# A change to a kernel

A Trainium2 kernel in raw Bass. Each change is traced through the code before it is run; then its result is given, and at the end why.

## The inputs

The reference program's inputs, by name, type and shape:

~~~text
x: float32 [6250, 128]
src: int32 [206250]
dst: int32 [206250]
edge_attr_128: float32 [206250, 128]
edge_attr_4: float32 [206250, 4]
edge_attr_8: float32 [206250, 8]
L0_gnn_W_l: float32 [128, 128]
L0_gnn_b_l: float32 [128]
L0_gnn_W_r: float32 [128, 128]
L0_gnn_b_r: float32 [128]
L0_gnn_W_e: float32 [128, 128]
L0_gnn_att: float32 [8, 16]
L0_gnn_b_att: float32 [128]
L0_gnn_W1: float32 [128, 512]
L0_gnn_b1: float32 [512]
L0_gnn_W2: float32 [512, 128]
L0_gnn_b2: float32 [128]
L0_gnn_g1: float32 [128]
L0_gnn_be1: float32 [128]
L0_gnn_g2: float32 [128]
L0_gnn_be2: float32 [128]
L1_gnn_W1_0e: float32 [32, 64]
L1_gnn_W1_1o: float32 [32, 64]
L1_gnn_W_mlp1: float32 [8, 64]
L1_gnn_W_mlp2: float32 [64, 64]
L1_gnn_Wp_00: float32 [64, 32]
L1_gnn_Wp_01: float32 [64, 32]
L1_gnn_Wp_10: float32 [64, 32]
L1_gnn_Wp_11: float32 [64, 32]
L1_gnn_W2_0e: float32 [64, 32]
L1_gnn_W2_1o: float32 [64, 32]
~~~

## The kernel

This version passes the check below. Parts that the changes do not touch are left out, as marked.

~~~python
import numpy as np
from contextlib import ExitStack
import concourse.bass as bass
from concourse import mybir
F32 = mybir.dt.float32
BF16 = mybir.dt.bfloat16
I32 = mybir.dt.int32
ALU = mybir.AluOpType
ACT = mybir.ActivationFunctionType
P = 128
N, E, D, H = 6250, 206250, 128, 8
O = D // H
# ... lines 13 to 15 left out
MUL, RADIAL, HID = 32, 8, 64
V3 = 3 * MUL
TG = 4
GE = TG * P
G = -(-E // GE)
T = G * TG
E_PAD = G * GE
# ... lines 23 to 28 left out
PARTS = 3
NARROW = P // PARTS
U = 8
# ... lines 32 to 36 left out
SELF_SCALE = MIX_C / float(np.sqrt(MUL))
FEAT_SCALE = 1.0 / float(np.sqrt(MUL))
CONV_SCALE = MIX_S / float(np.sqrt(2 * MUL) * np.sqrt(32.0) * np.sqrt(2.0))
CONV_SCALE_B = CONV_SCALE / float(np.sqrt(3.0))
class Step:
    def __init__(self, at, i=0, stride=U):
        self.at, self.i, self.stride = at, i, stride
    def back(self, n):
        return Step(self.at - n, self.i, self.stride)
# ... lines 46 to 48 left out
    def uses(self, n=1, by=1):
        base = (self.at // n + 1) * by
        return base if isinstance(self.i, int) else self.i * (self.stride // n * by) + base
    def slot(self, n):
        return self.at % n
def at_least(eng, sem, value):
    if not isinstance(value, int) or value > 0:
        eng.wait_ge(sem, value)
def steps(eng, total, peel, unroll, tail, body, last=0):
# ... lines 58 to 70 left out
B = 12
SPAN = 2 * B
# ... lines 73 to 79 left out
    at = []
# ... lines 81 to 92 left out
class Ring:
    def __init__(self, nc, ctx, q):
        self.q = q
        self.idx = ctx.enter_context(nc.sbuf_tensor("ring_idx", [P, 2, B * TG], I32))
        self.rows = ctx.enter_context(nc.sbuf_tensor("ring_rows", [P, SPAN, TG, D], F32))
# ... lines 98 to 103 left out
    def gather(self, pool, k):
# ... lines 105 to 109 left out
        for t in range(TG):
            pool.indirect_dma_start(self.rows[:, b, t, :], None, self.q["xl"][:, :],
# ... lines 112 to 116 left out
class Ahead:
    def __init__(self, nc, ctx, sb, q, attn_acc):
        self.q = q
        self.resid = attn_acc[:, :, :, :].rearrange("p t h o -> p t (h o)")[:, :, 0:D]
        self.acc = ctx.enter_context(nc.sbuf_tensor("c_acc_conv", [P, BLOCKS, 2 * D], F32))
        self.edge4 = sb["xT"][:, 0:T * 4].rearrange("p (t c) -> p t c", c=4)
        self.idx = [ctx.enter_context(nc.sbuf_tensor(f"ahead_idx{b}", [P, TG], I32)) for b in range(CONV_ND)]
        self.radial = ctx.enter_context(nc.sbuf_tensor("ahead_radial", [2 * RADIAL, CONV_ND, GE // 2], F32))
        self.rows = ctx.enter_context(nc.sbuf_tensor("ahead_rows", [P, U, TG, D], F32))
# ... lines 126 to 134 left out
    def load_radial(self, eng, k):
        for half in range(2):
            eng.dma_start(self.radial[half * RADIAL:(half + 1) * RADIAL, k.slot(CONV_ND), :],
                          self.q["radialT"][:, bass.ds(k.index(GE, half * (GE // 2)), GE // 2)]).then_inc(self.radial_loaded[k.slot(CONV_ND)], 16)
    def gather(self, pool, k):
# ... lines 140 to 142 left out
        for t in range(TG):
            pool.indirect_dma_start(self.rows[:, k.slot(U), t, :], None, self.q["feat"][:, :],
# ... lines 145 to 166 left out
def set_up(nc, sb, q, out, acc, ring):
    with ExitStack() as ctx:
        def tile(name, shape, dt=F32):
            return ctx.enter_context(nc.sbuf_tensor("set_" + name, shape, dt))
# ... lines 171 to 177 left out
        ROW_SLOTS = 5
        rows = tile("rows", [P, ROW_SLOTS, NB, D])
# ... lines 180 to 185 left out
        last_all, same = tile("last_all", [H, T], I32), tile("same", [H, 2, G + 1])
# ... lines 187 to 209 left out
        later = [(sb["W1"][:, :], q["L0_gnn_W1"]),
# ... lines 211 to 214 left out
                 (sb["Wp"][:, :, :], q["Wp"].rearrange("p (a n) -> p a n", a=2))]
        later += [(sb[name][:, :], q[name]) for name in ("mlp1", "mlp2", "W_feat", "W_convA", "W_convB")]
        assert len(later) == LATER
        with nc.Block() as block:
            @block.sync
            def _(sp):
                sp.dma_start(sb["W_l"][:, :], q["L0_gnn_W_l"]).then_inc(weights_loaded, 16)
                sp.dma_start(sb["b_l"][:, :], in_each("L0_gnn_b_l")).then_inc(weights_loaded, 16)
                for c, loaded in enumerate(x_loaded):
                    cols = slice(CHUNKS[c] * BN, CHUNKS[c + 1] * BN)
# ... lines 225 to 227 left out
                for n in range(BATCHES):
                    sp.wait_ge(rows_ready, n + 1)
                    sp.dma_start(nodes("xl", n), rows[:, n % ROW_SLOTS, :, :]).then_inc(xl_stored[n % ROW_SLOTS], 16)
# ... lines 231 to 255 left out
            def _(dve):
# ... lines 257 to 263 left out
                dve.tensor_copy(sb["row"][:, :], p_i[:, :])
                dve.wait_ge(weights_loaded, 64)
                for n in range(BATCHES):
                    dve.wait_ge(xl_projected, n + 1)
                    at_least(dve, xl_stored[n % ROW_SLOTS], n // ROW_SLOTS * 16)
                    nc.vector.tensor_tensor(rows[:, n % ROW_SLOTS, :, :], proj[:, n % 8, :].rearrange("p (t f) -> p t f", f=D), bc(sb["b_l"][:, :], 1, NB), ALU.add).then_inc(rows_ready, 1)
        with nc.Block() as block:
            @block.sync
            def _(sp):
                sp.dma_start(lines[:, :], q["dst_lines"]).then_inc(lines_loaded, 16)
                sp.dma_start(group_base[:, :], q["group_base"]).then_inc(lines_loaded, 16)
                for to, of in consts:
                    sp.dma_start(to, of).then_inc(consts_loaded, 16)
# ... lines 277 to 279 left out
                for to, of in later:
                    sp.dma_start(to, of).then_inc(ring.later_loaded, 16)
# ... lines 282 to 303 left out
            def _(act):
                for n in range(BATCHES + 1):
                    if n < BATCHES:
                        act.wait_ge(biased_ready, n + 1)
                        at_least(act, parts_stored[n % SLOTS], n // SLOTS * 16)
                        nc.scalar.activation(parts[:, n % SLOTS, :, 0, :], proj[:, n % 8, :].rearrange("p (t f) -> p t f", f=D), ACT.Copy).then_inc(high_ready, 1)
                    if n:
                        g = n - 1
                        act.wait_ge(rest_ready, g + 1)
                        nc.scalar.activation(parts[:, g % SLOTS, :, 1, :], proj[:, g % 8, :].rearrange("p (t f) -> p t f", f=D), ACT.Copy).then_inc(mid_ready, 1)
            @block.vector
            def _(dve):
# ... lines 316 to 337 left out
                dve.tensor_scalar(limit_sb[:, :], limit_sb[:, :], 2 * BIG, -BIG, ALU.mult, ALU.add).then_inc(limits_ready, 1)
# ... lines 339 to 354 left out
                dve.tensor_tensor(sb["csel"][:, :], same[:, 0, 0:G], same[:, 1, 0:G], ALU.mult).then_inc(selects, 1)
                short = [(0, FIRST)] + [(sum(SIZES[:n]), sum(SIZES[:n + 1])) for n in range(len(SIZES) - len(LAST), len(SIZES))]
                for lo, hi in short:
                    dve.tensor_tensor(sb["dsel"][:, lo:hi][:, ::-1], same[:, 0, lo:hi], same[:, 1, lo + 1:hi + 1], ALU.mult).then_inc(selects, 1)
                def by_block(ap):
                    return ap.rearrange("p (s j) -> p s j", j=B)
                dve.tensor_tensor(by_block(sb["dsel"][:, FIRST:SHORT])[:, :, ::-1], by_block(same[:, 0, FIRST:SHORT]), by_block(same[:, 1, FIRST + 1:SHORT + 1]), ALU.mult).then_inc(selects, 1)
# ... lines 362 to 364 left out
                dve.tensor_scalar(sb["csel"][:, :], sb["csel"][:, :], 2 * BIG, -BIG, ALU.mult, ALU.add)
                dve.tensor_scalar(sb["dsel"][:, :], sb["dsel"][:, :], 2 * BIG, -BIG, ALU.mult, ALU.add)
        return used
def attention(nc, sb, q, out, acc, ring):
    with ExitStack() as ctx:
        def tile(name, shape, dt=F32):
            return ctx.enter_context(nc.sbuf_tensor("attn_" + name, shape, dt))
        def bank(name, shape):
            return ctx.enter_context(nc.psum_tensor("attn_" + name, shape, F32))
        def sem(name):
            return ctx.enter_context(nc.semaphore("attn_" + name))
        U = SPAN
        NX = U
        ND = 4
        HX = H * OX
        ENDS, CHAIN, DROPS, FACTORS = TG * ROWS, TG * ROWS + 2 * B, TG * ROWS + 4 * B, TG * ROWS + 4 * B + H
        idx, xl_rows, idx_loaded, rows_gathered = ring.idx, ring.rows, ring.idx_loaded, ring.gathered
        attrT = sb["xT"][:, 0:ND * GE].rearrange("p (b e) -> p b e", b=ND)
        xr_win = tile("xr_win", [P, ND, TG, PARTS, D], BF16)
        rel = tile("rel", [P, ND, GE], BF16)
        limit = tile("limit", [ROWS, 2, GE + 1])
        onehot = tile("onehot", [P, 2, TG, P])
        far = tile("far", [P, TG, P])
        onehotT = tile("onehotT", [P, 2, GE], BF16)
        fifth = tile("fifth", [P, 2, GE])
        logits = tile("logits", [P, 2, TG, ROWS])
        top = tile("top", [ROWS, GE])
# ... lines 392 to 400 left out
        pre_ps = bank("pre_ps", [P, 2, GE])
        logit_ps = bank("logit_ps", [P, 2, GE])
        turn_ps = bank("turn_ps", [P, 2, GE])
        sums_ps = bank("sums_ps", [P, 2, GE])
# ... lines 405 to 423 left out
        def _(sp):
            def run(wins):
                rows = NARROW * PARTS if wins == 1 else P
                rel_line = q["rel_group"] if wins == 1 else q["rel_tile"]
                def body(k, live):
# ... lines 429 to 432 left out
                    sp.dma_start(rel[0:rows, b, :], rel_line[bass.ds(k.index(GE), GE)].rearrange("(a n) -> a n", a=1)
                                 .partition_broadcast(rows).rearrange("p a n -> p (a n)")).then_inc(rel_loaded[b], 16)
                    sp.dma_start(attrT[:, b, :], q["attrT"][:, bass.ds(k.index(GE), GE)]).then_inc(attr_xr_loaded[b], 16)
                    for w in range(wins):
                        base = sp.value_load(sb["tile_base"][0:1, bass.ds(k.index(TG, w), 1)], min_val=0, max_val=N)
                        if wins == 1:
                            sp.dma_start(xr_win[0:rows, b, 0, 0, :], q["xr_parts"][bass.ds(base, NARROW), :].rearrange("n (c f) -> (n c) f", c=PARTS)).then_inc(attr_xr_loaded[b], 16)
                        else:
                            sp.dma_start(xr_win[:, b, w, :, :], q["xr_parts"][bass.ds(base, rows), :].rearrange("n (c f) -> n c f", c=PARTS)).then_inc(attr_xr_loaded[b], 16)
# ... lines 442 to 448 left out
                    sp.dma_start(limit[j * H:(j + 1) * H, s.slot(2), :], q["limit"][bass.ds(k.index(GE), GE + 1)].rearrange("(a n) -> a n", a=1)
# ... lines 450 to 466 left out
        def _(pe):
            ident = sb["ident"]
            pe.wait_ge(zeroed, 4)
            def run(wins):
                def body(k, live):
# ... lines 472 to 483 left out
                    if live(1):
# ... lines 485 to 491 left out
                        for t in range(TG):
                            cols = slice(t * P, (t + 1) * P)
                            if wins == 1:
                                rows = NARROW * PARTS
                                last = nc.tensor.matmul(pre_ps[:, g.slot(2), cols], onehotT[0:rows, g.slot(2), cols], xr_win[0:rows, b, 0, 0, :], start=False, stop=t == TG - 1)
# ... lines 497 to 500 left out
                    for g in messages(k, 1, live):
# ... lines 502 to 504 left out
                        for t in range(TG):
                            to = sums_ps[:, g.slot(2), 0:HX] if wins == 1 else sums_ps[:, t // 2, t % 2 * 256:t % 2 * 256 + HX]
                            last = nc.tensor.matmul(to, onehot[:, g.slot(2), t, :], msg[:, g.slot(2), t, :, :].rearrange("p h o -> p (h o)"),
                                                    start=wins > 1 or t == 0, stop=wins > 1 or t == TG - 1)
                        last.then_inc(sums_ready, 1)
                    if closing(k, 5, live):
                        s, n, _ = closing(k, 5, live)
                        pe.wait_ge(max_steps, s.index(MS, M_RIGHT))
                        to = turn_ps[0:n * H, s.slot(2), CHAIN:CHAIN + 2 * B].rearrange("p (a j) -> p a j", a=2)
                        nc.tensor.matmul(to[:, 0, 0:n], heads_of[:, 0:n * H], left[:, s.slot(2), B - n:B], start=True, stop=True)
                        nc.tensor.matmul(to[:, 1, 0:n], heads_of[:, 0:n * H], right[:, B - n + 1:B + 1], start=True, stop=True).then_inc(max_turns, 1)
# ... lines 516 to 525 left out
        def _(act):
            def body(k, live):
# ... lines 528 to 535 left out
                if live(1):
# ... lines 537 to 539 left out
                    nc.scalar.activation(fifth[:, g.slot(2), :], pre_ps[:, g.slot(2), :], ACT.Copy, scale=0.2).then_inc(fifth_ready, 1)
# ... lines 541 to 549 left out
        def _(dve):
# ... lines 551 to 557 left out
            def run(wins):
                rows, row = (NARROW * PARTS, sb["window_row"]) if wins == 1 else (P, sb["row"])
                def body(k, live):
                    if live(0):
                        dve.wait_ge(rel_loaded[k.slot(ND)], k.uses(ND, 16))
                        at_least(dve, pre_ready, k.back(2).uses())
                        nc.vector.tensor_scalar(onehotT[0:rows, k.slot(2), :], rel[0:rows, k.slot(ND), :], row[0:rows, :], None, ALU.is_equal).then_inc(onehotT_ready, 1)
# ... lines 565 to 569 left out
                    for n in messages(k, 2 if wins == 1 else 1, live):
# ... lines 571 to 574 left out
                        if j == 0:
                            old = acc[:, bass.ds(block_of[0], 1), :, :].rearrange("p b h o -> p (b h) o")
                            nc.vector.tensor_tensor(old, old, bc(turn_ps[:, s.slot(2), FACTORS:FACTORS + H], 2, OX), ALU.mult).then_inc(factored, 1)
                            dve.wait_ge(factored, s.uses())
                        dve.wait_ge(sums_ready, n.uses())
                        for w in range(wins):
                            if w:
                                dve.wait_ge(acc_steps, first + 2 * w)
                            for part in range(2):
                                to = acc[:, bass.ds(block_of[w] + part, 1), :, :].rearrange("p b h o -> p (b h o)")
                                sums = sums_ps[:, n.slot(2), 0:HX] if wins == 1 else sums_ps[:, w // 2, w % 2 * 256:w % 2 * 256 + HX]
                                nc.vector.scalar_tensor_tensor(out=to, in0=sums, scalar=sb["pass_on" if part else "keep"][:, bass.ds(n.index(TG, w), 1)], in1=to,
                                                               op0=ALU.mult, op1=ALU.add).then_inc(acc_steps, 1)
                    if live(2):
# ... lines 589 to 591 left out
                        nc.vector.tensor_tensor(here, here, bc(sb["att"][:, :], 1, TG), ALU.mult).then_inc(weighed_ready, 1)
                    if closing(k, 7, live):
# ... lines 594 to 599 left out
                        nc.vector.tensor_scalar(drop_row[:, :], sb["iota"][0:H, :], sb["first_pos"][:, bass.ds(g.back(n - 1).index(), 1)], drop[:, :],
                                                ALU.is_equal, ALU.mult).then_inc(max_steps, 1)
                    if closing(k, 6, live):
# ... lines 603 to 606 left out
                        nc.vector.tensor_tensor(picked[0:R, :, 0:n], chain, bc(group_of[0:R, 0:n], 1, 2), ALU.mult).then_inc(max_steps, 1)
# ... lines 608 to 610 left out
                        nc.vector.tensor_tensor_scan(turn_ps[0:R, b, :], limit[0:R, b, 0:GE], logit_ps[0:R, b, :],
                                                     carry[0:R, 0:1], ALU.min, ALU.max).then_inc(max_steps, 1)
                        dve.wait_ge(max_steps, s.index(MS, M_CARRIED))
                        nc.vector.tensor_tensor_scan(top[0:R, ::-1], limit[0:R, b, GE:0:-1], turn_ps[0:R, b, ::-1],
# ... lines 615 to 626 left out
                    if closing(k, 4, live):
# ... lines 628 to 632 left out
                        nc.vector.tensor_tensor_scan(turn_ps[0:R, b, :], limit[0:R, b, 0:GE], logit_ps[0:R, b, :],
# ... lines 634 to 636 left out
                        nc.vector.tensor_tensor_scan(top[0:R, ::-1], limit[0:R, b, GE:0:-1], turn_ps[0:R, b, ::-1],
                                                     -BIG, ALU.min, ALU.max).then_inc(max_steps, 1)
                        dve.wait_ge(max_steps, s.index(MS, M_LOCAL))
                        nc.vector.tensor_tensor(ends[0:R, :, 0:n], bc(group_of[0:R, 0:n], 1, 2), bc(top[0:R, 0:GE:GE - 1], 2, n), ALU.mult).then_inc(max_steps, 1)
                    for g in messages(k, 0, live):
# ... lines 642 to 645 left out
                        to = msg[:, g.slot(2), :, :, :]
                        weights = turn_ps[:, s.slot(2), 0:TG * ROWS].rearrange("p (t r) -> p t r", t=TG)[:, :, j * H:(j + 1) * H]
                        nc.vector.tensor_copy(to[:, :, :, O], weights)
                        nc.vector.tensor_tensor(to[:, :, :, 0:O], xl_rows[:, g.slot(NX), :, :].rearrange("p t (h o) -> p t h o", o=O),
                                                bc(weights, 3, O), ALU.mult).then_inc(msg_ready, 1)
# ... lines 651 to 666 left out
def update_nodes(nc, sb, q, out, acc, done_with, ahead):
    with ExitStack() as ctx:
        def tile(name, shape, dt=F32):
            return ctx.enter_context(nc.sbuf_tensor("upd_" + name, shape, dt))
        def bank(name, shape):
            return ctx.enter_context(nc.psum_tensor("upd_" + name, shape, F32))
        def sem(name):
            return ctx.enter_context(nc.semaphore("upd_" + name))
# ... lines 675 to 686 left out
        hT_ps = bank("hT_ps", [P, BN])
        x2T_ps = bank("x2T_ps", [P, BN])
        hidden_ps = bank("hidden_ps", [P, 2, BN])
        ffn_ps = bank("ffn_ps", [P, NB, D])
        table_ps = bank("table_ps", [P, NB, 2 * D])
# ... lines 692 to 738 left out
        def _(pool):
# ... lines 740 to 744 left out
            def body(k, live):
# ... lines 746 to 749 left out
                if live(1):
# ... lines 751 to 753 left out
                    to = h_bias[:, g.slot(2), :, :]
                    nc.gpsimd.tensor_tensor(to, h[:, g.slot(2), :, :], bc(node_row("g1"), 1, NB), ALU.mult).then_inc(h_scaled, 1)
                    pool.wait_ge(h_scaled, g.uses())
                    nc.gpsimd.tensor_tensor(to, to, bc(shift[:, :], 1, NB), ALU.add).then_inc(h_bias_ready, 1)
                if live(0):
                    rows = x_rows[:, k.slot(4), :, :]
                    pool.wait_ge(x_loaded[k.slot(4)], k.uses(4, 16))
                    at_least(pool, h_ready, k.back(2).uses())
                    nc.gpsimd.tensor_tensor(x_bias[:, k.slot(2), :, :], rows, bc(node_row("b_att"), 1, NB), ALU.add).then_inc(x_bias_ready, 1)
                    pool.wait_ge(x_bias_ready, k.uses())
                    nc.gpsimd.tensor_tensor(rows, rows, bc(node_row("be2"), 1, NB), ALU.add).then_inc(x_be2_ready, 1)
# ... lines 765 to 809 left out
        def _(act):
            nc.scalar.activation(ahead.acc[:, 0:BLOCKS - LENT, :].rearrange("p t f -> p (t f)"), sb["iota"][:, 0:1].broadcast_to([P, (BLOCKS - LENT) * 2 * D]), ACT.Copy, scale=0.0)
            def body(k, live):
# ... lines 813 to 818 left out
                if live(3):
# ... lines 820 to 822 left out
                    nc.scalar.activation(x2T[:, :], x2T_ps[:, :], ACT.Copy).then_inc(x2T_ready, 1)
# ... lines 824 to 827 left out
                if live(3):
# ... lines 829 to 831 left out
                    nc.scalar.activation(feat[:, g.slot(2), :, :], table_ps[:, :, 0:D], ACT.Copy, scale=FEAT_SCALE).then_inc(feat_ready, 1)
            steps(act, BATCHES, PN, UN, LAGS, body)
        @block.vector
        def _(dve):
# ... lines 836 to 857 left out
            def normalise(norm, to, of, g):
                dve.wait_ge(norm.rstd_ready, g.uses())
                for t in range(NB):
                    last = nc.vector.tensor_scalar(to[:, t, :], of[:, t, :], norm.moments[:, t, 0:1], norm.rstd[:, t:t + 1], ALU.subtract, ALU.mult)
                return last
            dve.tensor_scalar(sb["W_convA"][:, :], sb["W_convA"][:, :], CONV_SCALE, None, ALU.mult)
            dve.tensor_scalar(sb["W_convB"][0:3 * MUL, :], sb["W_convB"][0:3 * MUL, :], CONV_SCALE, None, ALU.mult)
            dve.tensor_scalar(sb["W_convB"][3 * MUL:P, :], sb["W_convB"][3 * MUL:P, :], CONV_SCALE_B, None, ALU.mult)
# ... lines 866 to 869 left out
            def body(k, live):
                o, z = k.back(2), k.back(3)
                hs, vs = Chain(h_links, k.index(H_LINKS)), Chain(v_links, o.index(V_LINKS))
                h_k, v_o = h[:, k.slot(2), :, :], v[:, o.slot(2), :, :]
                if live(0):
                    here = acc[:, bass.ds(k.index(NB), NB), :, :].rearrange("p t h o -> p (t h) o")[:, :, 0:O]
                    hs.wait()
                    at_least(dve, h_ready, k.back(1).uses())
                    hs.link(nc.vector.tensor_tensor(y[:, :, :].rearrange("p t (h o) -> p (t h) o", o=O), here,
                                                    bc(den[:, 1, bass.ds(k.index(NB), NB), :].rearrange("p t h -> p (t h)"), 2, O), ALU.mult))
                if live(2):
                    dve.wait_ge(ffn_ready, o.uses())
                    dve.wait_ge(h_bias_ready, o.uses())
                    at_least(dve, x2_ready, o.back(2).uses())
                    vs.wait()
                    vs.link(nc.vector.tensor_tensor(v_o, ffn_ps[:, :, :], h_bias[:, o.slot(2), :, :], ALU.add))
                if live(0):
                    dve.wait_ge(x_bias_ready, k.uses())
                    hs.wait()
                    hs.link(nc.vector.tensor_tensor(y[:, :, :], y[:, :, :], x_bias[:, k.slot(2), :, :], ALU.add))
                if live(2):
                    measure(vs, norm_v, v_o)
                if live(0):
                    measure(hs, norm_h, y)
                if live(2):
                    aggregate(vs, norm_v)
                if live(0):
                    aggregate(hs, norm_h)
                if live(2):
                    spread(vs, norm_v)
                if live(0):
                    spread(hs, norm_h)
                if live(3):
                    at_least(dve, self_ready, z.back(2).uses())
                    normalise(norm_x2, x2[:, z.slot(2), :, :], v[:, z.slot(2), :, :], z).then_inc(x2_ready, 1)
                if live(2):
                    vs.link(normalise(norm_v, v_o, v_o, o))
                if live(0):
                    at_least(dve, h_turned, k.back(2).uses())
                    at_least(dve, h_bias_ready, k.back(2).uses())
                    normalise(norm_h, h_k, y, k).then_inc(h_ready, 1)
                if live(2):
                    vs.wait()
                    vs.link(nc.vector.tensor_tensor(v_o, v_o, bc(node_row("g2"), 1, NB), ALU.mult))
                if live(2):
                    dve.wait_ge(x_be2_ready, o.uses())
                    vs.wait()
                    vs.link(nc.vector.tensor_tensor(v_o, v_o, x_rows[:, o.slot(4), :, :], ALU.add))
                if live(2):
                    measure(vs, norm_x2, v_o)
                if live(4):
                    g = k.back(4)
                    dve.wait_ge(feat_ready, g.uses())
                    nc.vector.scalar_tensor_tensor(out=resid[:, bass.ds(g.index(NB), NB), :], in0=table_ps[:, :, D:2 * D], scalar=SELF_SCALE,
                                                   in1=x2[:, g.slot(2), :, :], op0=ALU.mult, op1=ALU.add).then_inc(self_ready, 1)
                if live(2):
                    at_least(dve, x2_ready, o.back(1).uses())
                    aggregate(vs, norm_x2)
                    spread(vs, norm_x2)
            steps(dve, BATCHES, PN, UN, LAGS, body)
def convolution(nc, sb, q, out, ahead):
    with ExitStack() as ctx:
        def tile(name, shape, dt=F32):
            return ctx.enter_context(nc.sbuf_tensor("conv_" + name, shape, dt))
        def bank(name, shape):
            return ctx.enter_context(nc.psum_tensor("conv_" + name, shape, F32))
        def sem(name):
            return ctx.enter_context(nc.semaphore("conv_" + name))
        NX = 8
        ND = CONV_ND
        HE = GE // 2
        DX = 2 * D
        acc, rows, radial, edge4 = ahead.acc, ahead.rows, ahead.radial, ahead.edge4
        idx_loaded, radial_loaded, rows_gathered, edge4_loaded = ahead.idx_loaded, ahead.radial_loaded, ahead.rows_gathered, ahead.edge4_loaded
        onehot = tile("onehot", [P, 2, TG, P])
        hid1 = tile("hid1", [2 * HID, 2, HE])
        hid2 = tile("hid2", [2 * HID, 2, HE])
        scaled = tile("scaled", [P, 2, TG, 2 * MUL])
        dots = tile("dots", [P, TG, 3, MUL])
        dot = tile("dot", [P, 2, TG, MUL])
        scal = tile("scal", [P, TG, MUL])
        vals = tile("vals", [P, 2, TG, DX])
        hid1_ps = bank("hid1_ps", [2 * HID, GE])
        hid2_ps = bank("hid2_ps", [2 * HID, GE])
        w_ps = bank("w_ps", [P, 2, TG, D])
        sums_ps = bank("sums_ps", [P, 2, GE])
        zeroed = sem("zeroed")
        onehot_ready, hid1_ready, gelu1_ready, hid2_ready, gelu2_ready = sem("onehot_ready"), sem("hid1_ready"), sem("gelu1_ready"), sem("hid2_ready"), sem("gelu2_ready")
        w_ready, scaled_ready, products, vals_ready = sem("w_ready"), sem("scaled_ready"), sem("products"), sem("vals_ready")
        sums_ready, acc_steps = sem("sums_ready"), sem("acc_steps")
        TAIL = 5
        PRODUCTS = 5
        block = ctx.enter_context(nc.Block())
        @block.sync
        def _(sp):
            def body(k, live):
                if not live(0) or (isinstance(k.i, int) and k.at < ND):
                    return
                at_least(sp, rows_gathered[k.back(ND).slot(NX)], k.back(ND).uses(NX, 16 * TG))
                ahead.load_idx(sp, k)
                at_least(sp, hid1_ready, k.back(ND).uses())
                ahead.load_radial(sp, k)
            steps(sp, G, PEEL, U, 0, body)
        @block.gpsimd
        def _(pool):
            def body(k, live):
                if not live(0) or (isinstance(k.i, int) and k.at < AHEAD):
                    return
                if not isinstance(k.i, int) or k.at >= NX:
                    pool.wait_ge(vals_ready, k.back(NX).uses())
                    pool.sem_inc(ahead.pool_turn, 1)
                ahead.gather(pool, k)
            steps(pool, G, PEEL, U, 0, body)
        @block.tensor
        def _(pe):
            def run(wins):
                def body(k, live):
                    if live(4):
                        g = k.back(4)
                        pe.wait_ge(vals_ready, g.uses())
                        pe.wait_ge(onehot_ready, g.uses())
                        at_least(pe, acc_steps, g.back(2 if wins == 1 else 1).uses(1, 2 * wins))
                        for t in range(TG):
                            to = sums_ps[:, g.slot(2), 0:DX] if wins == 1 else sums_ps[:, t // 2, t % 2 * DX:(t % 2 + 1) * DX]
                            last = nc.tensor.matmul(to, onehot[:, g.slot(2), t, :], vals[:, g.slot(2), t, :], start=wins > 1 or t == 0, stop=wins > 1 or t == TG - 1)
                        last.then_inc(sums_ready, 1)
                    if live(2):
                        g = k.back(2)
# ... lines 998 to 1004 stand in the diff
                        pe.wait_ge(gelu1_ready, g.uses())
                        at_least(pe, gelu2_ready, g.back(1).uses())
                        nc.tensor.matmul(hid2_ps[:, 0:HE], sb["mlp2"][:, :], hid1[:, g.slot(2), :], start=True, stop=True).then_inc(hid2_ready, 1)
                    if live(0):
                        pe.wait_ge(radial_loaded[k.slot(ND)], k.uses(ND, 32))
                        at_least(pe, gelu1_ready, k.back(1).uses())
                        nc.tensor.matmul(hid1_ps[:, 0:HE], sb["mlp1"][:, :], radial[:, k.slot(ND), :], start=True, stop=True).then_inc(hid1_ready, 1)
                steps(pe, G, PEEL, U, TAIL, body)
            by_width(pe, sb["narrow"], run)
        @block.scalar
        def _(act):
            act.wait_ge(edge4_loaded, 16)
            def body(k, live):
                if live(2):
                    g = k.back(2)
                    act.wait_ge(w_ready, g.uses())
                    at_least(act, vals_ready, g.back(2).uses())
                    for t in range(TG):
                        nc.scalar.activation(scaled[:, g.slot(2), t, :], w_ps[:, g.slot(2), t, 0:2 * MUL], ACT.Copy,
                                             scale=edge4[:, bass.ds(g.index(TG, t), 1), 0:1].rearrange("p t c -> p (t c)")).then_inc(scaled_ready, 1)
                if live(1):
                    g = k.back(1)
                    act.wait_ge(hid2_ready, g.uses())
                    at_least(act, w_ready, g.back(2).uses())
                    nc.scalar.activation(hid2[:, g.slot(2), :], hid2_ps[:, 0:HE], ACT.Gelu_apprx_tanh, scale=1.0 / float(np.sqrt(HID))).then_inc(gelu2_ready, 1)
                if live(0):
                    act.wait_ge(hid1_ready, k.uses())
                    at_least(act, hid2_ready, k.back(2).uses())
                    nc.scalar.activation(hid1[:, k.slot(2), :], hid1_ps[:, 0:HE], ACT.Gelu_apprx_tanh, scale=1.0 / float(np.sqrt(RADIAL))).then_inc(gelu1_ready, 1)
            steps(act, G, PEEL, U, TAIL, body)
        @block.vector
        def _(dve):
            dve.memset(acc[:, BLOCKS - LENT:BLOCKS, :], 0.0).then_inc(zeroed, 1)
            dve.wait_ge(zeroed, 1)
            dve.wait_ge(edge4_loaded, 16)
            def run(wins):
                def body(k, live):
                    if live(3):
                        g = k.back(3)
                        at_least(dve, sums_ready, g.back(2).uses())
                        for t in range(TG):
                            last = nc.vector.tensor_scalar(onehot[:, g.slot(2), t, :], sb["iota"][:, :], sb["dst_pos"][:, bass.ds(g.index(TG, t), 1)], None, ALU.is_equal)
                        last.then_inc(onehot_ready, 1)
                    if live(5):
                        g = k.back(5)
                        first = g.index(2 * wins)
                        for w in range(wins):
                            at = dve.value_load(sb["tile_block"][0:1, bass.ds(g.index(TG, w), 1)], min_val=0, max_val=BLOCKS - 2)
                            here, beyond = acc[:, bass.ds(at, 1), :].rearrange("p b f -> p (b f)"), acc[:, bass.ds(at + 1, 1), :].rearrange("p b f -> p (b f)")
                            sums = sums_ps[:, g.slot(2), 0:DX] if wins == 1 else sums_ps[:, w // 2, w % 2 * DX:(w % 2 + 1) * DX]
                            tile_at = bass.ds(g.index(TG, w), 1)
                            if w == 0:
                                dve.wait_ge(sums_ready, g.uses())
                            at_least(dve, acc_steps, first + 2 * w if w else first)
                            nc.vector.scalar_tensor_tensor(out=here, in0=sums, scalar=sb["keep"][:, tile_at], in1=here,
                                                           op0=ALU.mult, op1=ALU.add).then_inc(acc_steps, 1)
                            nc.vector.scalar_tensor_tensor(out=beyond, in0=sums, scalar=sb["pass_on"][:, tile_at], in1=beyond,
                                                           op0=ALU.mult, op1=ALU.add).then_inc(acc_steps, 1)
                    if live(3):
                        g = k.back(3)
                        s = g.slot(2)
                        r = rows[:, g.slot(NX), :, :]
                        e0 = r[:, :, 0:MUL]
                        e1 = r[:, :, MUL:D].rearrange("p t (c w) -> p t c w", c=3)
                        a1 = bc(edge4[:, bass.ds(g.index(TG), TG), 1:4], 3, MUL)
                        to, w = vals[:, s, :, :], w_ps[:, s, :, :]
                        at_least(dve, vals_ready, g.back(1).uses())
                        dve.wait_ge(rows_gathered[g.slot(NX)], g.uses(NX, 16 * TG))
                        nc.vector.tensor_tensor(dots[:, :, :, :], e1, a1, ALU.mult).then_inc(products, 1)
                        dve.wait_ge(scaled_ready, g.uses(1, TG))
                        nc.vector.tensor_tensor(scal[:, :, :], w[:, :, 2 * MUL:3 * MUL], e0, ALU.mult).then_inc(products, 1)
                        dve.wait_ge(products, g.index(PRODUCTS, 1))
                        nc.vector.tensor_tensor(dot[:, 0, :, :], dots[:, :, 0, :], dots[:, :, 1, :], ALU.add).then_inc(products, 1)
                        nc.vector.tensor_tensor(to[:, :, 0:MUL], scaled[:, s, :, 0:MUL], e0, ALU.mult)
                        dve.wait_ge(products, g.index(PRODUCTS, 3))
                        nc.vector.tensor_tensor(dot[:, 1, :, :], dot[:, 0, :, :], dots[:, :, 2, :], ALU.add).then_inc(products, 1)
                        nc.vector.tensor_tensor(to[:, :, MUL:D].rearrange("p t (c w) -> p t c w", c=3), e1, bc(scaled[:, s, :, MUL:2 * MUL], 2, 3), ALU.mult)
                        nc.vector.tensor_tensor(to[:, :, D:D + V3].rearrange("p t (c w) -> p t c w", c=3), bc(scal[:, :, :], 2, 3), a1, ALU.mult).then_inc(products, 1)
                        dve.wait_ge(products, g.index(PRODUCTS, 4))
                        nc.vector.tensor_tensor(to[:, :, D + V3:DX], dot[:, 1, :, :], w[:, :, 3 * MUL:4 * MUL], ALU.mult).then_inc(vals_ready, 1)
                steps(dve, G, PEEL, U, TAIL, body)
            by_width(dve, sb["narrow"], run)
def finish_nodes(nc, sb, q, out, ahead):
    with ExitStack() as ctx:
        def tile(name, shape, dt=F32):
            return ctx.enter_context(nc.sbuf_tensor("fin_" + name, shape, dt))
        def bank(name, shape):
            return ctx.enter_context(nc.psum_tensor("fin_" + name, shape, F32))
        def sem(name):
            return ctx.enter_context(nc.semaphore("fin_" + name))
        FULL = N // (NB * P)
        REST = N - FULL * NB * P
        USED = FULL + 1
        UN = 2
        PN = USED % UN + 2 * UN
        sumT_ps = bank("sumT_ps", [P, 2, NB, P])
        conv_ps = bank("conv_ps", [P, 2, NB, D])
        sumT = tile("sumT", [P, 2, 2, NB, P])
        v = tile("v", [P, 2, NB, D])
        done = tile("done", [P, 2, NB, D])
        stats = tile("stats", [P, NB, 6])
        moments = tile("moments", [P, NB, 2])
        spread = tile("spread", [P, NB])
        rstd = tile("rstd", [P, NB])
        turned, turn_copied, aggregate_turn = sem("turned"), sem("turn_copied"), sem("aggregate_turn")
        conv_ready, v_ready, spread_ready, rstd_ready = sem("conv_ready"), sem("v_ready"), sem("spread_ready"), sem("rstd_ready")
        done_ready, chain = sem("done_ready"), sem("chain")
        stored = [sem(f"stored{b}") for b in range(2)]
        block = ctx.enter_context(nc.Block())
        acc, resid = ahead.acc, ahead.resid
        @block.tensor
        def _(pe):
            def conv(n):
                pe.wait_ge(turn_copied, n + 1)
                at_least(pe, v_ready, n - 1)
                for t in range(NB):
                    nc.tensor.matmul(conv_ps[:, n % 2, t, :], sumT[:, n % 2, 0, t, :], sb["W_convA"][:, :], start=True, stop=False)
                    last = nc.tensor.matmul(conv_ps[:, n % 2, t, :], sumT[:, n % 2, 1, t, :], sb["W_convB"][:, :], start=False, stop=True)
                last.then_inc(conv_ready, 1)
            for n in range(USED):
                at_least(pe, turn_copied, n)
                for part in range(2):
                    for t in range(NB):
                        last = nc.tensor.transpose(sumT_ps[:, part, t, :], acc[:, n * NB + t, part * D:(part + 1) * D], sb["ident"][:, :])
                last.then_inc(turned, 1)
                if n:
                    conv(n - 1)
            conv(USED - 1)
        @block.scalar
        def _(act):
            def body(k, live):
                if not live(0):
                    return
                act.wait_ge(turned, k.uses())
                at_least(act, conv_ready, k.back(2).uses())
                nc.scalar.activation(sumT[:, k.slot(2), :, :, :], sumT_ps[:, :, :, :], ACT.Copy).then_inc(turn_copied, 1)
            steps(act, USED, PN, UN, 0, body)
        @block.gpsimd
        def _(pool):
            def body(k, live):
                if not live(0):
                    return
                pool.wait_ge(spread_ready, k.uses())
                nc.gpsimd.tensor_tensor(rstd[:, :], spread[:, :], sb["minus_half"][:, :], ALU.pow).then_inc(rstd_ready, 1)
            steps(pool, USED, PN, UN, 0, body)
        @block.vector
        def _(dve):
            def body(k, live):
                if live(0):
                    s = k.slot(2)
                    dve.wait_ge(conv_ready, k.uses())
                    at_least(dve, done_ready, k.back(2).uses())
                    nc.vector.tensor_tensor(v[:, s, :, :], conv_ps[:, s, :, :], resid[:, bass.ds(k.index(NB), NB), :], ALU.add).then_inc(v_ready, 1)
                    at_least(dve, chain, k.index(2))
                    dve.wait_ge(v_ready, k.uses())
                    for t in range(NB):
                        last = nc.vector.bn_stats(stats[:, t, :], v[:, s, t, :])
                    last.then_inc(chain, 1)
                if live(1):
                    g = k.back(1)
                    s = g.slot(2)
                    dve.wait_ge(rstd_ready, g.uses())
                    at_least(dve, stored[s], g.back(2).uses(2, 16))
                    for t in range(NB):
                        last = nc.vector.tensor_scalar(done[:, s, t, :], v[:, s, t, :], moments[:, t, 0:1], rstd[:, t:t + 1], ALU.subtract, ALU.mult)
# ... lines 1170 to 1199 left out
def program(nc, q, out):
    with ExitStack() as ctx:
        def tile(name, shape, dt=F32):
            return ctx.enter_context(nc.sbuf_tensor(name, shape, dt))
        sb = {}
        for name, shape in (("W_l", [P, D]), ("W_r", [P, D]), ("W_e", [P, D]), ("W1", [P, FF]), ("W2", [P, FC, D]), ("b1", [P, FC]), ("norm_columns", [P, 2]),
                            ("b_l", [P, D]), ("b_r", [P, D]), ("att", [P, D]), ("node_rows", [P, len(NODE_ROWS) * D]),
                            ("mlp1", [2 * RADIAL, 2 * HID]), ("mlp2", [2 * HID, 2 * HID]), ("Wp", [2 * HID, 2, D]), ("W_feat", [P, 2 * D]),
# ... lines 1208 to 1214 left out
        with nc.sbuf_tensor("c_acc_attn", [P, BLOCKS, H, OX], F32) as acc:
            with ExitStack() as rows:
                ring = Ring(nc, rows, q)
# ... lines 1218 to 1224 left out
def conv_weights(w):
    out = {name: np.zeros(shape, np.float32) for name, shape in (
        ("mlp1", (2 * RADIAL, 2 * HID)), ("mlp2", (2 * HID, 2 * HID)), ("Wp", (2 * HID, 2 * D)),
        ("W_feat", (P, 2 * D)), ("W_convA", (P, D)), ("W_convB", (P, D)))}
    for half in range(2):
        hid = slice(half * HID, (half + 1) * HID)
        out["mlp1"][half * RADIAL:(half + 1) * RADIAL, hid] = w["W_mlp1"]
        out["mlp2"][hid, hid] = w["W_mlp2"]
        out["Wp"][hid, half * D:(half + 1) * D] = np.concatenate([w["Wp_" + path] for path in ("00", "10", "01", "11")], axis=1)
    out["W_feat"][0:MUL, 0:MUL] = w["W1_0e"][:, 0:MUL]
    out["W_feat"][0:MUL, D:D + MUL] = w["W1_0e"][:, MUL:2 * MUL]
    out["W_convA"][0:MUL, 0:MUL] = w["W2_0e"][0:MUL, :]
    out["W_convB"][3 * MUL:4 * MUL, 0:MUL] = w["W2_0e"][MUL:2 * MUL, :]
    for c in range(3):
        lo = MUL * (c + 1)
        out["W_feat"][MUL + c:D:3, lo:lo + MUL] = w["W1_1o"][:, 0:MUL]
        out["W_feat"][MUL + c:D:3, D + MUL + c:2 * D:3] = w["W1_1o"][:, MUL:2 * MUL]
        out["W_convA"][lo:lo + MUL, MUL + c:D:3] = w["W2_1o"][MUL:2 * MUL, :]
        out["W_convB"][MUL * c:MUL * (c + 1), MUL + c:D:3] = w["W2_1o"][0:MUL, :]
    return out
def kernel(**inputs):
# ... lines 1246 to 1254 left out
    arrays |= {
# ... lines 1256 to 1259 left out
        "src_tiles": np.ascontiguousarray(padded(a["src"], E_PAD + B * GE).reshape(T + B * TG, P).T),
# ... lines 1261 to 1265 left out
        "group_base": np.repeat(dst[::GE], TG).reshape(LINES, TL),
# ... lines 1267 to 1280 left out
~~~

## The check

Each version is built for the chip and then run in the instruction-level simulator with its race detector on. The run must end, and the outputs must be finite and agree with the reference within bounds. A version can fail by a data race, a semaphore race, a deadlock, NaN or inf, wrong values, a read of memory that it has not written, or a refusal by the build. The simulator fills memory that was never written with NaN and refuses most reads of bytes that still belong to an earlier tile. The race detector takes semaphore waits and drains, with what follows from them, as order. Queue order serves between TensorE's matmuls and transposes, except in the row-tile case below; on another engine it does not order a compute instruction's write after an earlier compute instruction's read, whatever the distance. It also counts as data races, when nothing orders them, two engines on one PSUM bank and 32-partition quadrant, reads included; two matmuls from different row tiles of one tiling mode into one bank and quadrant; and two Pool instructions in which different Q7 cores both read or both write the same 16 partitions, the cores being counted from each operand's start partition. A wait on an engine's compute instruction covers its earlier compute instructions. Most reads of SBUF or PSUM bytes last written under another tensor's name are refused, padding included.

## Change 1, to the kernel above

~~~diff
--- before.py
+++ after.py
@@ -998,7 +998,9 @@
                         pe.wait_ge(gelu2_ready, g.uses())
                         at_least(pe, vals_ready, g.back(2).uses())
                         for c in range(2):
-                            last = nc.tensor.matmul(w_ps[:, g.slot(2), c:TG:2, :], hid2[:, g.slot(2), c * P:(c + 1) * P], sb["Wp"][:, :, :], start=True, stop=True)
+                            for half in range(2):
+                                rows = slice(half * HID, (half + 1) * HID)
+                                last = nc.tensor.matmul(w_ps[:, g.slot(2), 2 * half + c, :], hid2[rows, g.slot(2), c * P:(c + 1) * P], sb["Wp"][rows, half, :], start=True, stop=True)
                         last.then_inc(w_ready, 1)
                     if live(1):
                         g = k.back(1)
~~~

### Trace

1. The diff has one hunk, in the `live(2)` part of `convolution`'s tensor body. For each `c`, one matmul with 128 contraction rows and output `w_ps[:, g.slot(2), c:TG:2, :]` becomes two matmuls over `half`. Each takes `hid2[rows, ...]` and `sb["Wp"][rows, half, :]` on 64 partitions and writes `w_ps[:, g.slot(2), 2 * half + c, :]`. The buffers are `hid2`, `Wp` and `w_ps`. The waits and the single `last.then_inc(w_ready, 1)` stay.

2. Do the shapes and values agree? `hid2` is `[2 * HID, 2, HE]` = [128, 2, 256]. The stationary operand is now [64, 128], the moving operand [64, 128], and the output [128, 128] fp32, which is 512 bytes per partition.
 - Before, `c:TG:2` with c=0 named tiles 0 and 2, and with c=1 tiles 1 and 3. `Wp[:, 0, :]` fed the first of each pair and `Wp[:, 1, :]` the second.
 - Now (c, half) = (0,0), (0,1), (1,0), (1,1) write tiles 0, 2, 1, 3, so the coverage is the same.
 - `conv_weights` starts from `np.zeros` and fills `out["Wp"][hid, half * D:(half + 1) * D]` only, so the dropped rows were multiplied by zero.
 
 The arithmetic closes as equal.

3. Are the operands legal and written? Both operands start at partition 0 for half=0 and at 64 for half=1, allowed row positions with 64 rows each. `hid2` is written whole by the Gelu that increments `gelu2_ready`, and `pe.wait_ge(gelu2_ready, g.uses())` stands before the loop. `Wp` is loaded over all partitions through `later`. The wait that covers that load is left out, but the replaced matmul read the same bytes at the same point. No new name is read.

4. Do the start flags destroy a neighbour's result? All four matmuls have `start=True, stop=True`. Clearing `has_written` clears bits, not data, and nothing later accumulates into tiles 0 to 3 of that group. The four outputs are disjoint in columns. This closes on `start=True, stop=True`.

5. Which banks do they write? `w_ps` is `[P, 2, TG, D]` in F32, so one slot is 4 * 128 * 4 = 2048 bytes per partition, exactly one bank. `hid1_ps` and `hid2_ps` are `GE` = 512 floats each, also one bank apiece, so slot 0 and slot 1 each occupy a bank. All four matmuls of a group write one bank, on all 128 output partitions and so in all four quadrants.

6. Is queue order enough between them? A matmul's row tile comes from where its operands start in SBUF. With 64 rows at partition 0 it is the upper row tile, and with 64 rows at partition 64 the lower, both in the 64-row mode.
 - The Trainium skill's PSUM page says different row tiles cannot access the same bank at the same time and that software must synchronise them. It reports a collision error, or silently wrong sums for very narrow outputs.
 - Its TensorE page says matmuls on different row groups run concurrently, starting about 4 ns apart. It also says matmuls start and complete in program order, but that does not keep the overlapping writes apart.

 First trip, g=0, slot 0: (0,0) writes tile 0 from rows 0:64, then (0,1) writes tile 2 of the same bank from rows 64:128. No wait stands between them; `then_inc` comes only after the loop. Disjoint columns do not help, because the rule goes by bank and quadrant. (0,1) to (1,0) and (1,0) to (1,1) also alternate row tiles. A middle trip, g=101, does the same in slot 1, and the last, g=402 (G = 403), in slot 0. Before the change each matmul spanned 128 rows, so there was one row tile only. The check counts exactly this pair as a data race.

7. Do the other engines stay ordered? `w_ready` rises once per group, on (1,1), the last in program order, and a wait on it covers the earlier matmuls. ScalarE waits `w_ready` at `g.uses()`, and VectorE follows through `scaled_ready`. Reuse of a slot waits `vals_ready` at `g.back(2).uses()`: for g=2 that is the value for group 0. The counts are unchanged, so there is no deadlock or semaphore race.

8. Weighing: values, operands, flags and semaphore counts hold. The one fault is in step 6: adjacent matmuls from row tiles 0 and 64 write one `w_ps` bank and its quadrants with nothing between them. It is met at the first group on every schedule, since both are in one queue back to back. The forecast is that the race detector reports a PSUM data race between the two halves' matmuls.

Verdict before the run: it fails with a data race (chance of passing: 5 in 100).

### Result

The version failed with a data race.

~~~text
PsumBankConflict: PSUM bank conflict (core 0): PE WRITE(conv_w_ps) and the earlier PE WRITE(conv_w_ps) both use PSUM bank 2, partitions 0-31, and nothing orders them: the earlier instruction is PE instruction #5780 and engine PE is only synchronized with PE instructions through #5778. PSUM collision: two Tensor Engine matmuls from different row tiles (stationary operands at SBUF partitions 0 and 64, tiling mode 64x128) write the same PSUM bank quadrant (partitions 0-127 and 0-127) without ordering. The PE array runs different row tiles of one tiling mode concurrently; on trn2 this is NRT error 1004 (PSUM_COLLISION) at 4 or more fp32 columns per matmul and silently wrong sums at 1-2 columns.
Prior Instruction I-28594 :  PE Matmult wait:S[conv_gelu2_ready]>=1 out=[dt.float32@conv_w_ps_set:[[1024, 128], [1, 128]]] in=[dt.float32@c_Wp_set:[[256, 64], [1, 128]], dt.float32@conv_hid2_set:[[512, 64], [1, 128]]] start_tensor_calc=True stop_tensor_calc=True tile_size=(64, 128) tile_position=(0, 0) 
Current Instruction I-28595 :  PE Matmult out=[dt.float32@conv_w_ps_set+256:[[1024, 128], [1, 128]]] in=[dt.float32@c_Wp_set+16512:[[256, 64], [1, 128]], dt.float32@conv_hid2_set+32768:[[512, 64], [1, 128]]] start_tensor_calc=True stop_tensor_calc=True tile_size=(64, 128) tile_position=(64, 0) 
~~~

## Trying a fix

Step 6 found this: the stationary operands at partitions 0 and 64, mode 64x128, are halves 0 and 1 of the first group, and `conv_w_ps+256` is tile 2 in bank 2. Each half needs its own bank; a wait between halves would serialise them.

~~~diff
--- before.py
+++ after.py
@@ -952,5 +952,5 @@
         hid1_ps = bank("hid1_ps", [2 * HID, GE])
         hid2_ps = bank("hid2_ps", [2 * HID, GE])
-        w_ps = bank("w_ps", [P, 2, TG, D])
+        w_ps = bank("w_ps", [P, 2, TG, 2 * D])
         sums_ps = bank("sums_ps", [P, 2, GE])
         zeroed = sem("zeroed")
@@ -1001,5 +1001,5 @@
                             for half in range(2):
                                 rows = slice(half * HID, (half + 1) * HID)
-                                last = nc.tensor.matmul(w_ps[:, g.slot(2), 2 * half + c, :], hid2[rows, g.slot(2), c * P:(c + 1) * P], sb["Wp"][rows, half, :], start=True, stop=True)
+                                last = nc.tensor.matmul(w_ps[:, g.slot(2), 2 * half + c, 0:D], hid2[rows, g.slot(2), c * P:(c + 1) * P], sb["Wp"][rows, half, :], start=True, stop=True)
                         last.then_inc(w_ready, 1)
                     if live(1):
~~~

Each tile now starts 256 floats after the last, so tiles 0 and 1 (half 0) fill one bank and tiles 2 and 3 (half 1) the next. Slots use banks 2-3 and 4-5, and `sums_ps` moves to 6-7: exactly eight banks, a total `attention` already reaches. Readers slice only the first 128 columns, so the unwritten padding is untouched. Counts are unchanged. The small risk is a left-out PSUM reservation or a limit on reads that span two banks. Chance of passing: 93 in 100.

The patched version passed the check.

The pass confirms that the patch cures the fault: the halves of a group write different banks with no wait added, so they may still overlap. Values, counts and two-bank reads held too; the patched version was not run on a chip. It gives up PSUM: `w_ps` takes two more banks, half of each tile's 256 columns stays unused, and the printed tensors of `convolution` now fill all eight. "Each half needs its own bank" holds only if the overlap is kept.

## Why change 1 failed

The rule that decides the case is in the check's text and in the Trainium skill's PSUM page: different row tiles of one tiling mode may not write one bank and quadrant at the same time, even at disjoint columns. Before the change each matmul used all 128 rows, so there was one row tile and queue order was enough.

A chip would meet the fault too: the page measured error 1004 for such writes of at least 4 fp32 columns, and these have 128.

The trace in hindsight. The forecast was right. Steps 5 and 6 decided it and hold: the slot is one bank, and the message names the pair that step 6 found. The last group 402 follows from G = 403. Step 3 rested on the left-out wait for the load of `Wp`. The first run did not test the values in steps 2 and 4 or the counts in step 7 to the end, since the race came first. The patched version keeps them and passes, which bears them out.

To carry over. When matmuls of one tiling mode use different row tiles, as after a full-row matmul is split into row halves, check that those of different row tiles never write the same PSUM bank and quadrant unordered, even at disjoint columns; to keep them overlapping, give each row tile its own bank, or its own quadrants of the bank.
